# A change to a kernel

A Trainium2 kernel in raw Bass. Each change is traced through the code before it is run; then its result is given, and at the end why.

## The inputs

The reference program's inputs, by name, type and shape:

~~~text
x: float32 [8, 128, 256]
ctx_2048: float32 [8, 128, 256]
mask_BxS2_bk0: bool [8, 128]
L0_attn_W_attn: float32 [256, 768]
L0_attn_W_proj: float32 [256, 256]
L0_attn_lambda_q1: float32 [256]
L0_attn_lambda_k1: float32 [256]
L0_attn_lambda_q2: float32 [256]
L0_attn_lambda_k2: float32 [256]
L0_xattn_W_fc: float32 [256, 256]
L0_xattn_b_fc: float32 [256]
L0_xattn_W_q: float32 [256, 256]
L0_xattn_b_q: float32 [256]
L0_xattn_W_k: float32 [256, 256]
L0_xattn_b_k: float32 [256]
L0_xattn_W_v: float32 [256, 256, 1, 1]
L0_xattn_b_v: float32 [256]
L0_ffn_ln1_w: float32 [256]
L0_ffn_ln2_w: float32 [256]
L0_ffn_kv_d_w: float32 [256, 64]
L0_ffn_q_d_w: float32 [256, 64]
L0_ffn_k_u_w: float32 [64, 128]
L0_ffn_v_u_w: float32 [64, 256]
L0_ffn_q_u_w: float32 [64, 128]
L0_ffn_rope_k_w: float32 [256, 128]
L0_ffn_rope_q_w: float32 [64, 128]
L0_ffn_o_w: float32 [256, 256]
L0_ffn_sh_gate: float32 [256, 128]
L0_ffn_sh_up: float32 [256, 128]
L0_ffn_sh_down: float32 [128, 256]
L0_ffn_r_gate: float32 [7, 256, 128]
L0_ffn_r_up: float32 [7, 256, 128]
L0_ffn_r_down: float32 [7, 128, 256]
L0_ffn_router_w: float32 [256, 7]
L0_ffn_router_b: float32 [7]
L1_attn_Wq: float32 [256, 256]
L1_attn_Wk: float32 [256, 256]
L1_attn_Wv: float32 [256, 256]
L1_attn_Wo: float32 [256, 256]
L1_attn_gamma: float32 [16]
L1_attn_beta: float32 [16]
L1_ffn_router_w: float32 [64, 256]
L1_ffn_gate_up_proj: float32 [64, 128, 256]
L1_ffn_down_proj: float32 [64, 256, 64]
L1_ffn_shared_gate_w: float32 [64, 256]
L1_ffn_shared_up_w: float32 [64, 256]
L1_ffn_shared_down_w: float32 [256, 64]
L1_ffn_shared_expert_gate_w: float32 [1, 256]
~~~

## The kernel

This version passes the check below. Parts that the changes do not touch are left out, as marked.

~~~python
from contextlib import ExitStack
import numpy as np
import concourse.bass as bass
from concourse import mybir
F32 = mybir.dt.float32
BF16 = mybir.dt.bfloat16
F32R = mybir.dt.float32r
I32 = mybir.dt.int32
U8 = mybir.dt.uint8
ALU = mybir.AluOpType
ACT = mybir.ActivationFunctionType
AX_X = mybir.AxisListType.X
P = 128
NB = 8
D = 256
KC = D // P
NH = 16
HD = D // NH
EPS = 1e-5
NEG = -1e30
LAT = 64
RD = 8
E0, E1 = 8, 65
BLK = 768
HIGH = -4096
OUT0 = 0.8
C_ID, C_TRI, C_NEG, C_COS, C_SIN, C_MASK, C_SEL, C_R = 0, 128, 256, 384, 512, 640, 644, 646
C_END = 646 + 16
WEIGHTS = {
# ... lines 30 to 36 left out
ROWS = {"lam": 4 * D, "bv": D, "rb": E0, "gb": 2 * HD}
class Phase:
    total = {}
    def __init__(self, name, fires, turns=NB):
        self.name, self.fires = name, fires
        self.base = dict(Phase.total)
        for s, n in fires.items():
            Phase.total[s] = Phase.total.get(s, 0) + n * turns
def build(nc, t_in, out):
# ... lines 46 to 54 left out
    MLA0 = Phase("mla0", dict(soft, rms_e=1, rms_p=1, xc0=1, lat_ps=1, lat_sb=1, rot_ps=1, rope_a=1, rope_b=1, k_sb=1, q_sb=1,
                              hsq=1, hms=1, hpw=1, hn=1, xh=1, **proj))
    ROUTE0 = Phase("route0", dict(common, ht_m=1, ht_h=1, ht=1, lg_ps=1, lg_sb=1))
    RULE0 = Phase("rule0", dict(lg_e=1, r1=1, r2=1, r3=8, r4=1, r5=1, r6=1, cb=1, cbt_ps=2, cbt_sb=2), turns=1)
    MOE0 = Phase("moe0", dict(bst=8, bag=8, bve=2, bpw=2, x_out=8), turns=1)
    ATTN1 = Phase("attn1", dict(attn, **norm, fm_g=1, fm_b=1, fm_s=1, fm_c=1, fm_q=1, fm_v=1, fm_e=1, fm_p=1, fm_r=1, fm_y=1, yt_ps=1,
                                k_a=1, qk_a=1, sub=2, exp=2, ze=1, **proj))
    XATTN1 = Phase("xattn1", dict(common, s_ps=1, mxr=1, mx=1, exp=1, pt_ps=1, pt_a=1, pr_ps=1, rec=1, rv=1,
                                  z_sb=1, bst=1, bag=1, bve=1, bpw=1, x_out=1))
    ROUTE1 = Phase("route1", dict(common, ht_m=1, ht_h=1, ht=1, lg_ps=1, lg_sb=1))
# ... lines 65 to 67 left out
    with ctx:
        def sb(name, shape, dt=F32):
            return ctx.enter_context(nc.sbuf_tensor(name, shape, dt))
        def sem(name):
            return ctx.enter_context(nc.semaphore(name))
        X = sb("X", [P, NB, D])
        H = sb("H", [P, NB, D])
        CTX = sb("CTX", [P, NB, D])
        CTXT = sb("CTXT", [P, KC, NB, P])
        HTh, HTl = sb("HTh", [P, KC, NB, P], F32R), sb("HTl", [P, KC, NB, P], F32R)
        xm = sb("xm", [P, KC, P])
        VA = sb("VA", [P, NB, NH, HD + 1])
        W = {n: sb(n, [P, c]) for n, c in WEIGHTS.items()}
        R = {n: sb("row_" + n, [P, c]) for n, c in ROWS.items()}
        CONST = sb("CONST", [P, C_END])
        MKU = sb("MKU", [P, NB * P // 4], mybir.dt.int32)
        MK = sb("MK", [P, NB, P])
        MKN = sb("MKN", [P, NB, P], BF16)
        VALID = sb("VALID", [P, NB])
# ... lines 87 to 102 left out
        SM = sb("SM", [P, NH, P])
        PR = sb("PR", [P, NH, P])
        PT = sb("PT", [P, NH, P])
# ... lines 106 to 109 left out
        O = sb("O", [P, D])
        OT = sb("OT", [P, KC, P])
# ... lines 112 to 137 left out
        def lent(buf, k, n):
            return buf[:, :, :].rearrange("p h t -> p (h t)")[:, k * n:k * n + n]
        wb = [lent(PR, k, NB * P) for k in range(2)]
        sil, hid0 = [lent(SM, k, 512) for k in (0, 1)], [lent(SM, k, 512) for k in (2, 3)]
# ... lines 142 to 147 left out
        S = ctx.enter_context(nc.psum_tensor("S", [P, 2048], F32))
        T = [ctx.enter_context(nc.psum_tensor(f"T{k}", [P, 512], F32)) for k in range(2)]
        M = ctx.enter_context(nc.psum_tensor("M", [P, 512], F32))
        OB = ctx.enter_context(nc.psum_tensor("OB", [P, 512], F32))
        N_INIT = 19
        HALVES = (slice(0, 64), slice(64, P))
        ident = CONST[:, C_ID:C_ID + P]
# ... lines 155 to 161 left out
        s_cbd, s_out = [sem("s_cbd0"), sem("s_cbd1")], sem("s_out")
        s_blk = [sem("s_blk0"), sem("s_blk1")]
        s_wb = [sem("s_wb0"), sem("s_wb1")]
        s_bm, s_bh, s_bl = sem("s_bm"), sem("s_bh"), sem("s_bl")
        s_hm, s_hh, s_hl = sem("s_hm"), sem("s_hh"), sem("s_hl")
        s_gu, s_sil, s_h0, s_hid, s_dn = sem("s_gu"), sem("s_sil"), sem("s_h0"), sem("s_hid"), sem("s_dn")
        WGROUP = {"w0_qk": "a", "w0_v": "a", "w0_o": "a", "wx_fc": "b", "wx_q": "b", "wx_k": "b", "wx_v": "b",
                  "cols": "b", "wm_lat": "c", "wm_kx": "c", "wm_kr": "c", "wm_up": "c", "wm_qr": "c", "wm_o": "c",
                  "w_rt0": "d", "w1_qk": "e", "w1_v": "e", "w1_o": "e", "w_rt1": "e"}
        NW = {g: 16 * sum(1 for v in WGROUP.values() if v == g) for g in "abcde"}
        def wait(eng, ph, s, i, k=0, past=False):
            per = ph.fires.get(s, 0)
            if per == 0 and (k or not (isinstance(i, int) or past)):
                return
            if per == 0:
                i = 0
            v = ph.base.get(s, 0) + per * i + k
            if isinstance(v, int) and v <= 0:
                return
            eng.wait_ge(sems[s], v)
        s_apart = {"dve": sem("s_apart_dve"), "pool": sem("s_apart_pool"), "act": sem("s_apart_act")}
        def apart(eng, who):
            eng.sem_inc(s_apart[who], 1)
        def at(buf, i):
            return buf[:, i, :] if isinstance(i, int) else buf[:, bass.ds(i, 1), :]
        def logits(i):
            return M[:, 256:512] if isinstance(i, int) and i == 0 else OB
        def wv(n, k=KC):
            return W[n][:, :].rearrange("p (k n) -> p k n", k=k)
        def col(c):
            return W["cols"][:, c:c + 1]
        XT_SCALE = {"mla0": 0, "route0": 2}
        QB, KB, FB = 4, 6, 8
        D0 = nc.dram_tensor("route0_w", (E0, NB * P), F32, kind="Internal").ap()
        D1 = nc.dram_tensor("route1_w", (E1, NB * P), F32, kind="Internal").ap()
        block = ctx.enter_context(nc.Block())
        MOES = {
            "moe0": dict(ph=MOE0, prev=ROUTE0, rule=RULE0, w=t_in["blocks0"], dram=D0, cols=E0, n=8, scale=0.125, u0=0, dmas=1),
            "moe1": dict(ph=MOE1, prev=ROUTE1, rule=RULE1, w=t_in["blocks1"], dram=D1, cols=E1, n=33, scale=1.0, u0=16, dmas=2),
        }
        BEFORE = {"moe0": 0, "moe1": MOES["moe0"]["n"] // 2 * MOES["moe0"]["dmas"]}
        def spread_in(name, k):
            m = MOES[name]
            return (BEFORE[name] + m["dmas"] * k) * 16 if isinstance(k, int) else k * (16 * m["dmas"]) + 16 * BEFORE[name]
        def landed(name, k):
            k0 = MOES[name]["u0"] // 4
            return (k0 + k) * 16 if isinstance(k, int) else k * 16 + 16 * k0
        @block.sync
        def _(sp):
            sp.dma_start(CONST[:, :], t_in["consts"]).then_inc(s_cst, 16)
            sp.dma_start(X[:, 0:2, :], t_in["x"].rearrange("b t d -> t b d")[:, 0:2, :]).then_inc(s_x0, 16)
            def weights(g):
                for n, gg in WGROUP.items():
                    if gg == g:
                        sp.dma_start(W[n][:, :], t_in[n]).then_inc(s_w[g], 16)
            weights("a")
            for n in ROWS:
                sp.dma_start(R[n][:, :], t_in["row_" + n].to_broadcast([P, ROWS[n]])).then_inc(s_row, 16)
            sp.dma_start(X[:, 2:NB, :], t_in["x"].rearrange("b t d -> t b d")[:, 2:NB, :]).then_inc(s_x1, 16)
            weights("b")
            sp.dma_start(CTXT[:, :, :, :].rearrange("p k b t -> p k (b t)"),
                         t_in["ctxT"].rearrange("(k p) n -> p k n", p=P)).then_inc(s_ctxt, 16)
            weights("c")
            weights("d")
            weights("e")
            sp.dma_start(CTX[:, :, :], t_in["ctx"].rearrange("b t d -> t b d")).then_inc(s_ctx, 16)
            sp.dma_start(MKU[:, :], t_in["mask"].to_broadcast([P, NB * P // 4])).then_inc(s_mk, 16)
            def moe(name, which):
                m = MOES[name]
                dr, u0, n_blocks = m["dram"], m["u0"], m["n"]
                def load_w(n, slot):
                    src = m["w"][n] if isinstance(n, int) else m["w"][bass.ds(n, 1), :, :]
                    sp.dma_start(blk[slot][:, :], src).then_inc(s_blk[slot], 16)
                def load_b(n, slot):
                    def spread(e, p0, np_):
                        row = dr[e:e + 1, :] if isinstance(e, int) else dr[bass.ds(e, 1), :]
                        sp.dma_start(wb[slot][p0:p0 + np_, :], row.to_broadcast([np_, NB * P])).then_inc(s_wb[slot], 16)
                    first = isinstance(n, int) and n == 0
                    if which == 0:
                        spread(E0 - 1 if first else n - 1, 0, P)
                    else:
                        spread(E1 - 1 if first else n * 2 - 2, 0, 64)
                        spread(E1 - 1 if first else n * 2 - 1, 64, 64)
                if which == 1:
                    sp.wait_ge(s_bh, u0 // 2)
                    sp.wait_ge(s_bl, u0 // 2)
                    sp.wait_ge(s_hid, u0)
                load_w(0, 0)
                load_w(1, 1)
                wait(sp, m["rule"], "cbt_sb", 0, 2)
                sp.dma_start(dr.rearrange("e (b t) -> e b t", b=NB), cbT[0:m["cols"], :, :]).then_inc(s_cbd[which], 16)
                sp.wait_ge(s_cbd[which], 16)
                load_b(0, 0)
                load_b(1, 1)
                def reload(n, slot, split, used):
                    sp.wait_ge(s_bm, split)
                    sp.wait_ge(s_bl, split)
                    load_w(n, slot)
                    sp.wait_ge(s_hid, used)
                    load_b(n, slot)
                with sp.Fori(0, (n_blocks - 2) // 2) as j:
                    for k in range(2):
                        reload(j * 2 + (2 + k), k, j * 2 + (u0 // 2 + 1 + k), j * 4 + (u0 + 2 + 2 * k))
                if n_blocks % 2:
                    reload(n_blocks - 1, 0, u0 // 2 + n_blocks - 2, u0 + 2 * (n_blocks - 2))
            moe("moe0", 0)
            moe("moe1", 1)
            for i in range(0, NB, 2):
                wait(sp, MOE1, "x_out", 0, i + 2)
                sp.dma_start(out.rearrange("b t d -> t b d")[:, i:i + 2, :], X[:, i:i + 2, :]).then_inc(s_out, 16)
            sp.wait_ge(s_out, 16 * (NB // 2))
        def blocks(eng, m, split, unit, early=False):
            u0, n_blocks = m["u0"], m["n"]
            def block(n, u, slot, k, nxt):
                if nxt and early:
                    split(*nxt)
                unit(0, u, slot, k)
                if nxt and not early:
                    split(*nxt)
                unit(1, u + 1, slot, k)
# ... lines 282 to 285 left out
            for n in range(2 * ((n_blocks - 2) // 2) + 1, n_blocks):
                nxt = (n + 1, (n + 1) % 2, (n + 1) // 2 + 1) if n + 1 < n_blocks else None
                block(n, u0 + 2 * n, n % 2, n // 2 + 1, nxt)
        def walk(turn, eng, start=None, rule=None, experts=None, last=None):
            for name, chain in (("moe0", [ATTN0, XATTN0, MLA0, ROUTE0]), ("moe1", [ATTN1, XATTN1, ROUTE1])):
                turn(None, None, (chain[0], 0), None)
                for n, ph in enumerate(chain):
                    prev, nxt = (chain[n - 1] if n else None), (chain[n + 1] if n + 1 < len(chain) else None)
                    turn((ph, 0), (prev, NB - 1) if prev else None, (ph, 1), (prev, NB - 2) if prev else None)
                    turn((ph, 1), (ph, 0), (ph, 2), (prev, NB - 1) if prev else None)
                    with eng.Fori(2, NB - 1) as i:
                        turn((ph, i), (ph, i - 1), (ph, i + 1), (ph, i - 2))
                    turn((ph, NB - 1), (ph, NB - 2), (nxt, 0) if nxt else None, (ph, NB - 3))
                m = MOES[name]
                if start is not None:
                    start(m)
                if rule is not None:
                    rule(m["rule"])
                if experts is not None:
                    experts(m, name)
                if last is not None:
                    last(m["ph"])
        @block.gpsimd
        def _(pool):
# ... lines 310 to 313 left out
            for j in range(6):
                pool.memset(mr8[:, :, 2 + j:3 + j], -2.0 - j).then_inc(s_pinit, 1)
            pool.memset(cbs0[:, :, E0 - 1:E0], 1.0).then_inc(s_pinit, 1)
            pool.memset(stat[:, :, :, :], 0.0).then_inc(s_pinit, 1)
            pool.wait_ge(s_cst, 16)
            pool.wait_ge(s_pinit, N_INIT)
            def power(ph, i, s_in, s_out_, out_, in_, n=1):
                wait(pool, ph, s_in, i, 1)
                pool.tensor_tensor(out_, in_, neghalf[:, 0:n], ALU.pow).then_inc(sems[s_out_], 1)
            def a0(ph, i):
                if "rms_p" in ph.fires:
                    power(ph, i, "rms_e", "rms_p", rms[:, 2:3], rms[:, 1:2])
            def a1(ph, i, old):
# ... lines 327 to 333 left out
                if ph in (ATTN1, XATTN1):
                    return
                wait(pool, ph, "k_sb" if ph is MLA0 else "k_a", i, 1)
                masked(ph, i, 0)
                if old and ph in (ATTN0, XATTN0):
                    d2(*old)
                masked(ph, i, 1)
            def e(ph, i):
                if ph is XATTN0:
                    if isinstance(i, int) and i == 0:
                        pool.wait_ge(s_row, 16 * len(ROWS))
                    wait(pool, ph, "xcur", i, 1)
                    wait(pool, ATTN0, "x_out", i, 1)
                    apart(pool, "pool")
                    pool.tensor_tensor(at(X, i), at(X, i), R["bv"][:, :], ALU.add).then_inc(sems["xbv"], 1)
            def d2(ph, i):
                if "bve" in ph.fires:
                    power(ph, i, "bve", "bpw", rstd[:, :], bve[:, :])
                if ph is MLA0:
                    power(ph, i, "hms", "hpw", hrm[:, 2:3], hrm[:, 1:2])
                    wait(pool, ph, "hpw", i, 1)
                    apart(pool, "pool")
                    pool.tensor_tensor(at(H, i), z[:, :], hrm[:, 2:3].to_broadcast([P, D]), ALU.mult).then_inc(sems["hn"], 1)
            def masked(ph, i, c):
                if c == 0:
                    wait(pool, ph, "s_ps", i)
                pool.tensor_tensor(
                    mv[:, c, :, :], raw[:, c, :].unsqueeze(1).to_broadcast([P, 4, P]),
                    CONST[:, C_MASK:C_MASK + 4].unsqueeze(2).to_broadcast([P, 4, P]),
                    ALU.mult).then_inc(sems["mv_sb"], 1)
            def y(ph, i):
                if ph is ATTN1:
                    wait(pool, ph, "k_a", i, 1)
                    masked(ph, i, 0)
                    masked(ph, i, 1)
            def splitter(m):
                b0 = m["u0"] // 2
                def split(n, slot, k):
                    pool.wait_ge(s_bm, n + (b0 + 1))
                    if not isinstance(n, int) or n + b0 >= 2:
                        pool.wait_ge(s_dn, n * 2 + (2 * b0 - 2))
                    pool.tensor_tensor(blkl[slot][:, :], blk[slot][:, :], blkm[:, :], ALU.subtract).then_inc(s_bl, 1)
                return split
            def start(m):
                splitter(m)(0, 0, 1)
            def experts(m, name):
                blocks(pool, m, splitter(m), lambda *a: None)
            def last(ph):
                for h in range(2):
                    wait(pool, ph, "bve", 0, h + 1)
                    pool.tensor_tensor(rstd8[:, 4 * h:4 * h + 4], bve8[:, 4 * h:4 * h + 4], neghalf[:, 0:4],
                                       ALU.pow).then_inc(sems["bpw"], 1)
            def turn(now, before, after, old):
                if old and not (now and now[0] in (ATTN0, XATTN0)):
                    d2(*old)
                if now:
                    a1(*now, old)
                    y(*now)
                if after:
                    a0(*after)
                    e(*after)
# ... lines 395 to 406 left out
                        act.wait_ge(sems["x_out"], MOE0.base["x_out"] + 1 + i)
# ... lines 408 to 411 left out
            def tokens(ph, i):
                wait_src(ph, i)
                wait(act, ph, "xt_ps", i)
                if "rms_e" in ph.fires:
                    wait(act, ph, "rms_e", i)
                    apart(act, "act")
                    act.activation(junk_a[:, :], at(X, i), ACT.Square,
                                   accum_out=rms[:, 0:1]).then_inc(sems["xc0"], 1)
                else:
                    apart(act, "act")
                    act.activation(xcur[:, :], at(H if ph is ROUTE0 else X, i), ACT.Copy).then_inc(sems["xcur"], 1)
            def scaled(ph, i):
                if "rms_e" in ph.fires:
                    wait(act, ph, "rms_p", i, 1)
                    apart(act, "act")
                    act.activation(xcur[:, :], at(X, i), ACT.Copy,
                                   scale=rms[:, 2:3]).then_inc(sems["xcur"], 1)
# ... lines 429 to 496 left out
            def values(ph, i):
                if ph in (ROUTE0, ROUTE1):
                    wait(act, ph, "ht_m", i, 1)
                    dst = HTh[:, :, i, :] if isinstance(i, int) else HTh[:, :, bass.ds(i, 1), :]
                    apart(act, "act")
                    act.activation(dst, xm[:, :, :], ACT.Copy).then_inc(sems["ht_h"], 1)
                    return
                if "v_ps" not in ph.fires:
                    return
                wait(act, ph, "v_ps", i, 1)
                dst = VA[:, i, :, 0:HD] if isinstance(i, int) else VA[:, bass.ds(i, 1), :, 0:HD]
                act.activation(dst, M[:, 256:512].rearrange("p (h d) -> p h d", h=NH), ACT.Copy).then_inc(sems["va_sb"], 1)
            def y(ph, i):
                if ph is ATTN1:
                    t1 = T[1][:, :].rearrange("p (k t) -> p k t", t=P)
                    wait(act, ph, "yt_ps", i, 1)
                    wait(act, ph, "mv_sb", i)
                    wait(act, ph, "s_ps", i)
                    act.activation(raw[:, :, :], t1[:, 0:KC, :], ACT.Copy).then_inc(sems["k_a"], 1)
                    for r_, rows in enumerate(HALVES):
                        ins = act.activation(stat[rows, :, r_, :], t1[rows, KC:2 * KC, :], ACT.Copy)
                    ins.then_inc(sems["qk_a"], 1)
# ... lines 519 to 524 left out
                    act.activation(PR[:, 0, :], S[:, 0:P], ACT.Exp, scale=1.0 / 16, bias=mxm[:, 1:2], accum_out=recm[:, 0:1]).then_inc(sems["exp"], 1)
# ... lines 526 to 530 left out
                    act.activation(PT[:, hs, :], SM[:, hs, :], ACT.Square, scale=0.25).then_inc(sems["exp"], 1)
# ... lines 532 to 534 left out
                                   scale=1.0 if ph is ATTN0 else 0.25).then_inc(sems["exp"], 1)
            def root(ph, i):
                if ph is ATTN1:
                    wait(act, ph, "fm_e", i, 1)
                    act.activation(fms[:, 3, :], fms[:, 2, :], ACT.Sqrt).then_inc(sems["fm_p"], 1)
# ... lines 540 to 553 left out
            def d1(ph, i):
                if "ot_ps" in ph.fires:
                    wait(act, ph, "ot_ps", i, 1)
                    act.activation(OT[:, :, :], M[:, 0:D], ACT.Copy).then_inc(sems["ot_sb"], 1)
# ... lines 558 to 571 left out
            def splitter(m):
                b0 = m["u0"] // 2
                def split(n, slot, k):
                    act.wait_ge(s_bm, n + (b0 + 1))
                    if not isinstance(n, int) or n + b0 >= 2:
                        act.wait_ge(s_dn, n * 2 + (2 * b0 - 2))
                    act.activation(blkh[slot][:, :], blkm[:, :], ACT.Copy).then_inc(s_bh, 1)
                return split
            def start(m):
                splitter(m)(0, 0, 1)
            def experts(m, name):
                def high(half, u):
                    act.wait_ge(s_hm, u + 1)
                    if not isinstance(u, int) or u >= 2:
                        act.wait_ge(s_dn, u - 1)
                    act.activation(hidh[half][:, :], hidm[half][:, :], ACT.Copy).then_inc(s_hh, 1)
                def unit(half, u, slot, k):
                    act.wait_ge(s_gu, u + 1)
                    if not isinstance(u, int) or u >= 2:
                        act.wait_ge(s_hid, u - 1)
                    act.activation(sil[half][:, :], T[half][:, :], ACT.Silu).then_inc(s_sil, 1)
                    high(half, u)
# ... lines 594 to 624 left out
        def _(dve):
# ... lines 626 to 644 left out
            def a0(ph, i):
                if "rms_e" in ph.fires:
                    wait(dve, ph, "xc0", i, 1)
                    wait(dve, ph, "rms_p", i)
                    dve.tensor_scalar(rms[:, 1:2], rms[:, 0:1], 1.0 / D, EPS, ALU.mult, ALU.add).then_inc(sems["rms_e"], 1)
            def reference_features(ph, i):
                if ph is XATTN0:
                    wait(dve, ph, "rn_ps", i, 1)
                    wait(dve, ph, "xbv", i, 1)
                    dve.tensor_tensor(at(X, i), M[:, 0:D], at(X, i), ALU.add).then_inc(sems["x_ref"], 1)
# ... lines 655 to 685 left out
                def g(c_):
                    return R["gb"][:, c_ * HD:c_ * HD + HD].unsqueeze(1).to_broadcast([P, 2 * NH, HD])
                def per_head(k):
                    return fms[:, k, :].unsqueeze(2).to_broadcast([P, 2 * NH, HD])
# ... lines 690 to 711 left out
            def rule(ph):
                if ph is RULE0:
                    rule0(ph)
                else:
                    rule1(ph)
# ... lines 717 to 737 left out
            def rule1(ph):
# ... lines 739 to 751 left out
                wait(dve, ph, "r4", 0, 1)
                dve.tensor_tensor(es[:, :, :], ex[:, :, 0:64], sel[:, :, :], ALU.mult).then_inc(sems["r5"], 1)
                wait(dve, ph, "r5", 0, 1)
                dve.reciprocal(cbs1[:, :, 64], rsm[:, 2, :])
# ... lines 756 to 759 left out
                dve.tensor_tensor(cbs1[:, :, 0:64], es[:, :, :], rsm[:, 1, :].unsqueeze(2).to_broadcast([P, NB, 64]),
                                  ALU.mult).then_inc(sems["cb"], 1)
            def b(ph, i, h, after):
                if ph in (ROUTE0, ROUTE1):
                    return
                if ph is XATTN1:
                    if h:
                        return
                    if isinstance(i, int) and i == 0:
                        wait(dve, ph, "sub", i)
                    wait(dve, ph, "s_ps", i, 1)
                    wait(dve, ph, "exp", i)
                    dve.tensor_reduce(mxm[:, 0:1], S[:, 0:P], AX_X, ALU.max).then_inc(sems["mxr"], 1)
                    wait(dve, ph, "mxr", i, 1)
                    dve.tensor_scalar(mxm[:, 1:2], mxm[:, 0:1], -1.0 / 16, None, ALU.mult).then_inc(sems["mx"], 1)
                    return
                hs = slice(8 * h, 8 * h + 8)
                s_in = S[:, 1024 * h:1024 * h + 1024].rearrange("p (h t) -> p h t", h=8)
                wait(dve, ph, "s_ps", i, h + 1)
                if ph is ATTN1:
                    wait(dve, ph, "exp", i)
                    dve.tensor_tensor(SM[:, hs, :], s_in, tri.unsqueeze(1).to_broadcast([P, 8, P]),
                                      ALU.mult).then_inc(sems["sub"], 1)
                    return
                dve.tensor_reduce(mx[:, hs], s_in, AX_X, ALU.max).then_inc(sems["mx"], 1)
                if h and after:
                    reference_features(*after)
                wait(dve, ph, "mx", i, h + 1)
                wait(dve, ph, "exp", i)
                dve.tensor_tensor(SM[:, hs, :], s_in, mx[:, hs].unsqueeze(2).to_broadcast([P, 8, P]),
                                  ALU.subtract).then_inc(sems["sub"], 1)
            def c(ph, i, part):
                if ph in (ROUTE0, ROUTE1):
                    return
                if ph is XATTN1:
                    if part:
                        return
                    wait(dve, ph, "exp", i, 1)
                    wait(dve, ph, "z_sb", i)
                    dve.reciprocal(recm[:, 1:2], recm[:, 0:1]).then_inc(sems["rec"], 1)
                    wait(dve, ph, "rec", i, 1)
                    v = VALID[:, i:i + 1] if isinstance(i, int) else VALID[:, bass.ds(i, 1)]
                    dve.tensor_tensor(recm[:, 2:3], recm[:, 1:2], v, ALU.mult).then_inc(sems["rv"], 1)
                    return
                if part == 0:
# ... lines 805 to 811 left out
                if ph is ATTN1:
                    dve.tensor_scalar(mx[:, :], den, EPS, None, ALU.add).then_inc(sems["ze"], 1)
                    wait(dve, ph, "ze", i, 1)
                    den = mx[:, :]
# ... lines 816 to 818 left out
                dve.tensor_tensor(O[:, :].rearrange("p (h d) -> p h d", h=NH), ob[:, :, 0:HD],
                                  rec[:, :].unsqueeze(2).to_broadcast([P, NH, HD]), ALU.mult).then_inc(sems["o_sb"], 1)
            def layernorm(ph, i):
                wait(dve, ph, "z_sb", i, 1)
                dve.bn_stats(bst[:, :], z[:, :]).then_inc(sems["bst"], 1)
                wait(dve, ph, "bst", i, 1)
                apart(dve, "dve")
                dve.bn_aggr(bag[:, :], bst[:, :]).then_inc(sems["bag"], 1)
                wait(dve, ph, "bag", i, 1)
                dve.tensor_scalar(bve[:, :], bag[:, 1:2], EPS, None, ALU.add).then_inc(sems["bve"], 1)
                wait(dve, ph, "bpw", i, 1)
                dve.tensor_scalar(at(X, i), z[:, :], bag[:, 0:1], rstd[:, 0:1], ALU.subtract, ALU.mult).then_inc(sems["x_out"], 1)
            def d2(ph, i):
                if ph in (ROUTE0, ROUTE1):
                    return
                wait(dve, ph, "x_out", i)
                if ph is XATTN0:
                    wait(dve, ph, "o_sb", i, 1)
                    dve.tensor_tensor(z[:, :], O[:, :], at(X, i), ALU.add).then_inc(sems["z_sb"], 1)
                elif ph is XATTN1:
                    wait(dve, ph, "pr_ps", i, 1)
                    wait(dve, ph, "rv", i, 1)
                    dve.scalar_tensor_tensor(z[:, :], in0=OB[:, 0:D], scalar=recm[:, 2:3], in1=at(X, i),
                                             op0=ALU.mult, op1=ALU.add).then_inc(sems["z_sb"], 1)
                elif ph is ATTN0:
                    wait(dve, ph, "pr_ps", i, 1)
                    dve.scalar_tensor_tensor(z[:, :], in0=OB[:, 0:D], scalar=OUT0, in1=at(X, i),
                                             op0=ALU.mult, op1=ALU.add).then_inc(sems["z_sb"], 1)
                elif ph is MLA0:
                    wait(dve, ph, "pr_ps", i, 1)
                    wait(dve, ph, "hn", i)
                    dve.tensor_tensor(z[:, :], OB[:, 0:D], at(X, i), ALU.add).then_inc(sems["z_sb"], 1)
                    wait(dve, ph, "z_sb", i, 1)
                    dve.tensor_tensor(at(X, i), z[:, :], at(X, i), ALU.add).then_inc(sems["xh"], 1)
                    dve.tensor_tensor_reduce(out=junk[:, :], in0=z[:, :], in1=z[:, :], scale=1.0, scalar=0.0,
                                             op0=ALU.mult, op1=ALU.add, accum_out=hrm[:, 0:1]).then_inc(sems["hsq"], 1)
                    wait(dve, ph, "hsq", i, 1)
                    dve.tensor_scalar(hrm[:, 1:2], hrm[:, 0:1], 1.0 / D, EPS, ALU.mult, ALU.add).then_inc(sems["hms"], 1)
                    return
                else:
                    wait(dve, ph, "pr_ps", i, 1)
                    dve.tensor_tensor(z[:, :], OB[:, 0:D], at(X, i), ALU.add).then_inc(sems["z_sb"], 1)
                layernorm(ph, i)
            def splitter(m):
                b0 = m["u0"] // 2
                def split(n, slot, k):
                    dve.wait_ge(s_blk[slot], landed(m["ph"].name, k))
                    if not isinstance(n, int) or n + b0 >= 1:
                        dve.wait_ge(s_bh, n + b0)
                        dve.wait_ge(s_bl, n + b0)
                    dve.tensor_scalar(blkm[:, :].bitcast(I32), blk[slot][:, :].bitcast(I32), HIGH, None,
                                      ALU.bitwise_and).then_inc(s_bm, 1)
                return split
            def start(m):
                splitter(m)(0, 0, 1)
            def experts(m, name):
                ub = [M, OB]
                def unit(half, u, slot, k):
                    later = not isinstance(u, int) or u >= 2
                    dve.wait_ge(s_gu, u + 1)
                    dve.wait_ge(s_wb[slot], spread_in(name, k))
                    if later:
                        dve.wait_ge(s_hid, u - 1)
                    dve.scalar_tensor_tensor(hid0[half][:, :], in0=ub[half][:, :], scalar=m["scale"],
                                             in1=wb[slot][:, 512 * half:512 * half + 512],
                                             op0=ALU.mult, op1=ALU.mult).then_inc(s_h0, 1)
                    dve.wait_ge(s_h0, u + 1)
                    dve.wait_ge(s_sil, u + 1)
                    if later:
                        dve.wait_ge(s_hl, u - 1)
                    dve.tensor_tensor(hid[half][:, :], hid0[half][:, :], sil[half][:, :], ALU.mult).then_inc(s_hid, 1)
                    dve.wait_ge(s_hid, u + 1)
                    if later:
                        dve.wait_ge(s_hh, u - 1)
                    dve.tensor_scalar(hidm[half][:, :].bitcast(I32), hid[half][:, :].bitcast(I32), HIGH, None,
                                      ALU.bitwise_and).then_inc(s_hm, 1)
                    dve.wait_ge(s_hm, u + 1)
                    if later:
                        dve.wait_ge(s_dn, u - 1)
                    dve.tensor_tensor(hidl[half][:, :], hid[half][:, :], hidm[half][:, :], ALU.subtract).then_inc(s_hl, 1)
                blocks(dve, m, splitter(m), unit, early=True)
                if name == "moe0":
                    dve.wait_ge(s_mk, 16)
                    dve.tensor_copy(MK[:, :, :].rearrange("p b t -> p (b t)"), MKU[:, :].bitcast(U8)).then_inc(s_init, 1)
                    dve.wait_ge(s_init, 4)
                    dve.tensor_reduce(VALID[:, :], MK[:, :, :], AX_X, ALU.max)
                    dve.tensor_scalar(MKN[:, :, :], MK[:, :, :], -NEG, NEG, ALU.mult, ALU.add).then_inc(s_mk2, 1)
            def last(ph):
                m = MOES[ph.name]
                for h in range(2):
# ... lines 909 to 914 left out
                    wait(dve, ph, "bag", 0, 4 * h + 4)
                    dve.tensor_scalar(bve8[:, 4 * h:4 * h + 4], bag8[:, 4 * h:4 * h + 4, 1], EPS, None, ALU.add).then_inc(sems["bve"], 1)
                for h in range(2):
                    wait(dve, ph, "bpw", 0, h + 1)
                    for i in range(4 * h, 4 * h + 4):
                        dve.tensor_scalar(X[:, i, :], S[:, i * D:i * D + D], bag8[:, i, 0:1], rstd8[:, i:i + 1],
                                          ALU.subtract, ALU.mult).then_inc(sems["x_out"], 1)
            def turn(now, before, after, old):
                if now:
# ... lines 924 to 946 left out
        def _(pe):
            pe.wait_ge(s_cst, 16)
            def mm(out_, lhsT, rhs, start=True, stop=True, **kw):
                return pe.matmul(out_, lhsT, rhs, start=start, stop=stop, **kw)
            def over_k(out_, lhsT, rhs):
                for k in range(KC):
                    ins = mm(out_, lhsT(k), rhs(k), start=(k == 0), stop=(k == KC - 1))
                return ins
            def a0(ph, i):
                wait(pe, ph, "xcur", i, 1)
                wait(pe, ph, "va_sb", i)
                if isinstance(i, int) and i < 2:
                    wait(pe, ph, "lg_sb", i)
                wait(pe, ph, "xt_sb", i)
                for k in range(KC):
                    ins = pe.transpose(M[:, k * P:k * P + P], xcur[:, k * P:k * P + P], ident)
                ins.then_inc(sems["xt_ps"], 1)
            def a1(ph, i):
# ... lines 965 to 970 left out
                if ph in (ROUTE0, ROUTE1):
                    n = E0 if ph is ROUTE0 else E1
                    w = wv("w_rt0" if ph is ROUTE0 else "w_rt1")
                    if first:
                        pe.wait_ge(s_w["d" if ph is ROUTE0 else "e"], NW["d" if ph is ROUTE0 else "e"])
                    if not first:
                        wait(pe, ph, "lg_sb", i)
                        wait(pe, ph, "z_sb", i, past=True)
                    over_k(logits(i)[:, 0:n], lambda k: xT[:, k, :], lambda k: w[:, k, :]).then_inc(sems["lg_ps"], 1)
                    return
                if ph is XATTN1:
                    cx = CTXT[:, :, i, :] if isinstance(i, int) else CTXT[:, :, bass.ds(i, 1), :]
                    wait(pe, ph, "exp", i)
                    if first:
                        wait(pe, ph, "sub", i)
                        pe.wait_ge(s_mk2, 1)
                    mk = MKN[:, i, :] if isinstance(i, int) else MKN[:, bass.ds(i, 1), :]
# ... lines 988 to 1058 left out
            def y(ph, i):
                if ph is ATTN1:
                    wait(pe, ph, "fm_y", i, 1)
                    y = fm1[:, :, :].rearrange("p h d -> p (h d)")
                    for c in range(4):
                        ins = pe.transpose(T[1][:, c * P:c * P + P], y[:, c * P:c * P + P], ident)
                    ins.then_inc(sems["yt_ps"], 1)
            def b(ph, i, js):
# ... lines 1067 to 1073 left out
                else:
                    wait(pe, ph, "qk_a", i, 1)
                wait(pe, ph, "sub", i)
                if ph is ATTN1 and isinstance(i, int):
                    wait(pe, MOE0, "x_out", 0, NB)
                for j in js:
                    c, r = j // 2, j % 2
# ... lines 1081 to 1086 left out
            def c(ph, i, now, part):
                if ph in (ROUTE0, ROUTE1):
                    return
                if ph is XATTN1:
                    if part:
                        return
                    wait(pe, ph, "exp", i, 1)
                    pe.transpose(T[0][:, 0:P], PR[:, 0, :], ident).then_inc(sems["pt_ps"], 1)
                    cx = CTX[:, i, :] if isinstance(i, int) else CTX[:, bass.ds(i, 1), :]
                    if isinstance(i, int):
                        pe.wait_ge(s_ctx, 16)
                    wait(pe, ph, "pt_a", i, 1)
                    wait(pe, ph, "z_sb", i)
                    mm(OB[:, 0:D], PT[:, 0, :], cx).then_inc(sems["pr_ps"], 1)
                    return
                def pv(q):
# ... lines 1103 to 1105 left out
                    if ph is ATTN1:
                        wait(pe, ph, "exp", i, q // 2 + 1)
                    else:
                        copied(q)
# ... lines 1110 to 1114 left out
                def copied(q):
                    wait(pe, ph, "pt_d" if q == 1 else "pt_a", i, (1, 1, 2, 3)[q])
                def pt(q):
                    if q % 2 == 0:
                        wait(pe, ph, "exp", i, q // 2 + 1)
                    if q < 2:
                        free(now, q)
                    else:
                        copied(q - 2)
                    for h in range(4):
                        ins = pe.transpose(T[1 - q % 2][:, h * P:h * P + P], PR[:, 4 * q + h, :], ident)
                    ins.then_inc(sems["pt_ps"], 1)
# ... lines 1127 to 1140 left out
            def free(now, q):
                if now:
                    ph, i = now
                    if q:
                        wait(pe, ph, "qk_a", i, 1)
                        wait(pe, ph, "rope_a", i, 1)
                    else:
                        wait(pe, ph, "rope_b", i, 1)
            def d1(ph, i, after):
                if "ot_ps" not in ph.fires:
                    return
                if after:
                    ph2, i2 = after
                    wait(pe, ph2, "xt_sb", i2, 1)
                    if ph2 is MLA0:
                        wait(pe, ph2, "lat_sb", i2, 1)
                    if ph2 is ATTN1:
                        wait(pe, ph2, "va_sb", i2, 1)
                wait(pe, ph, "o_sb", i, 1)
                for k in range(KC):
                    ins = pe.transpose(M[:, k * P:k * P + P], O[:, k * P:k * P + P], ident)
                ins.then_inc(sems["ot_ps"], 1)
            def d2(ph, i):
                if "ot_ps" not in ph.fires:
                    return
                w = wv({"attn0": "w0_o", "mla0": "wm_o", "attn1": "w1_o"}[ph.name])
                wait(pe, ph, "ot_sb", i, 1)
                over_k(OB[:, 0:D], lambda k: OT[:, k, :], lambda k: w[:, k, :]).then_inc(sems["pr_ps"], 1)
            def rule(ph):
                cbs = cbs0 if ph is RULE0 else cbs1
                wait(pe, ph, "cb", 0, 1)
                wait(pe, ph, "z_sb", 0, past=True)
                for i in range(NB):
                    bank = (OB, T[1])[i // 4]
                    ins = pe.transpose(bank[0:cbs.shape[2], i % 4 * P:i % 4 * P + P], cbs[:, i, :], ident)
                    if i % 4 == 3:
                        ins.then_inc(sems["cbt_ps"], 1)
            def stages(m):
                u0, ub = m["u0"], [M, OB]
                def parts3(out_, left, right, start=True, stop=True, **kw):
                    (lh, ll), (rh, rl) = left, right
                    mm(out_, lh, rl, start=start, stop=False, **kw)
                    mm(out_, lh, rh, start=False, stop=False, **kw)
                    return mm(out_, ll, rh, start=False, stop=stop, **kw)
                def gate_up(half, u, slot, n):
                    if half == 0:
                        pe.wait_ge(s_bh, n + (u0 // 2 + 1))
                        pe.wait_ge(s_bl, n + (u0 // 2 + 1))
                    if not isinstance(u, int) or u >= 2:
                        pe.wait_ge(s_sil, u - 1)
                        pe.wait_ge(s_h0, u - 1)
                    w = [b[slot][:, 0:512].rearrange("p (g k n) -> p g k n", g=2, k=KC) for b in (blkh, blkl)]
                    for g, bank in ((1, ub[half]), (0, T[half])):
                        for k in range(KC):
                            ins = parts3(bank[:, :], [w_[:, g, k, :] for w_ in w],
                                         [h_[:, k, 4 * half:4 * half + 4, :] for h_ in (HTh, HTl)],
                                         start=(k == 0), stop=(k == KC - 1))
                    ins.then_inc(s_gu, 1)
                def down(half, u, slot):
                    pe.wait_ge(s_hh, u + 1)
                    pe.wait_ge(s_hl, u + 1)
                    for t in range(4):
                        tok = 4 * half + t
                        ins = parts3(S[:, D * tok:D * tok + D], [h_[half][:, t * P:t * P + P] for h_ in (hidh, hidl)],
                                     [b[slot][:, 512:768] for b in (blkh, blkl)],
                                     start=False, stop=False, skip_group_check=True)
                    ins.then_inc(s_dn, 1)
                return gate_up, down
            def start(m):
                prev = m["prev"]
                wait(pe, m["ph"], "exp", 0)
                wait(pe, m["ph"], "sub", 0)
                if m["ph"] is MOE0:
                    wait(pe, MLA0, "xh", NB)
                else:
                    wait(pe, XATTN1, "x_out", NB)
                for j in range(4):
                    mm(S[:, 512 * j:512 * j + 512], ident, X[:, 2 * j:2 * j + 2, :], stop=False, skip_group_check=True)
                wait(pe, prev, "ht", NB)
                wait(pe, prev, "ht_h", NB)
                wait(pe, prev, "xt_sb", NB)
                wait(pe, prev, "lg_sb", NB)
                stages(m)[0](0, m["u0"], 0, 0)
            def experts(m, name):
                u0, n_blocks = m["u0"], m["n"]
                gate_up, down = stages(m)
                wait(pe, m["rule"], "cbt_sb", 0, 2)
                gate_up(1, u0 + 1, 0, 0)
                down(0, u0, 0)
                with pe.Fori(0, (n_blocks - 1) // 2) as j:
                    for k in range(4):
                        slot, half = 1 - k // 2, k % 2
                        u = j * 4 + (u0 + 2 + k)
                        gate_up(half, u, slot, j * 2 + (1 + k // 2))
                        down(1 - half, j * 4 + (u0 + 1 + k), (0, 1, 1, 0)[k])
                if n_blocks % 2 == 0:
                    u = u0 + 2 * (n_blocks - 1)
                    gate_up(0, u, 1, n_blocks - 1)
                    down(1, u - 1, 0)
# ... lines 1240 to 1267 left out
                    if now:
                        b(*now, (2, 3))
                else:
                    if now:
                        b(*now, (1,))
                    if before and before[0] is not ATTN1:
                        c(*before, now, 2)
                    if after and not router:
                        a0(*after)
                    if after and after[0] is XATTN0:
                        e(*after)
                    if now:
                        b(*now, (2,))
                    if after and after[0] is MLA0:
                        e(*after)
                    if now:
                        b(*now, (3,))
                if before:
                    if not early:
                        d1(*before, after)
                    d2(*before)
            walk(turn, pe, start, rule, experts)
def constants():
    c = np.zeros((P, C_END), np.float32)
    p, t = np.arange(P)[:, None], np.arange(P)[None, :]
    c[:, C_ID:C_ID + P] = p == t
    c[:, C_TRI:C_TRI + P] = p <= t
    c[:, C_NEG:C_NEG + P] = np.where(t > p, np.float32(NEG), np.float32(0))
    inv = np.float32(1) / np.power(np.float32(10000), np.arange(0, RD, 2, dtype=np.float32) / np.float32(RD))
    ang = np.outer(np.arange(P, dtype=np.float32), inv.astype(np.float32)).astype(np.float32)
    emb = np.concatenate([ang, ang], axis=-1).T
    for row in range(P):
        d = row % HD
        if d < RD:
            c[row, C_COS:C_COS + P] = 1
        else:
            c[row, C_COS:C_COS + P] = np.cos(emb[d - RD])
            c[row, C_SIN:C_SIN + P] = np.sin(emb[d - RD]) * (-1 if d - RD < RD // 2 else 1)
        c[row, C_MASK + row % 64 // HD] = 1
        c[row, C_SEL + (0 if d < RD else 1)] = np.float32(8 ** -0.5) if d < RD else 1
    return c
def kernel(**inputs):
    import concourse.bacc as bacc
    from concourse.bass_utils import run_bass_kernel_spmd as run
    a = {n: np.asarray(v) for n, v in inputs.items()}
    def chunks(w):
        return np.ascontiguousarray(w.reshape(-1, P, w.shape[1]).transpose(1, 0, 2).reshape(P, -1))
    def row(*vs):
        return np.ascontiguousarray(np.concatenate([v.reshape(-1) for v in vs])[None, :])
    h, d = np.arange(NH)[:, None], np.arange(HD)[None, :]
    half = HD // 2
# ... lines 1319 to 1321 left out
    swap = np.concatenate([rope[:, RD // 2:], rope[:, :RD // 2]], axis=1)
    def spread(plain, roped, order):
        src = plain if plain is not None else roped
        w = np.zeros((src.shape[0], NH, HD), np.float32)
        if plain is not None:
            w[:, :, :RD] = plain.reshape(-1, NH, RD)
        if roped is not None:
            w[:, :, RD:] = roped[:, order]
        return w.reshape(-1, D)
    kr, qr = a["L0_ffn_rope_k_w"], a["L0_ffn_rope_q_w"]
    up = np.zeros((P, 3, D), np.float32)
# ... lines 1333 to 1344 left out
    def block(gate, upw, down):
        return np.concatenate([chunks(gate), chunks(upw), down], axis=1)
# ... lines 1347 to 1376 left out
    t_in = {n: nc.dram_tensor("in_" + n, v.shape, mybir.dt.from_np(v.dtype), kind="ExternalInput").ap()
            for n, v in arrays.items()}
    out = nc.dram_tensor("out_0", (NB, P, D), F32, kind="ExternalOutput").ap()
# ... lines 1380 to 1383 left out
~~~

## The check

Each version is built for the chip and then run in the instruction-level simulator with its race detector on. The run must end, and the outputs must be finite and agree with the reference within bounds. A version can fail by a data race, a semaphore race, a deadlock, NaN or inf, wrong values, a read of memory that it has not written, or a refusal by the build. The simulator fills memory that was never written with NaN and refuses most reads of bytes that still belong to an earlier tile.

## Change 1, to the kernel above

~~~diff
--- before.py
+++ after.py
@@ -876,12 +876,15 @@
                 def unit(half, u, slot, k):
                     later = not isinstance(u, int) or u >= 2
                     dve.wait_ge(s_gu, u + 1)
-                    dve.wait_ge(s_wb[slot], spread_in(name, k))
-                    if later:
-                        dve.wait_ge(s_hid, u - 1)
-                    dve.scalar_tensor_tensor(hid0[half][:, :], in0=ub[half][:, :], scalar=m["scale"],
-                                             in1=wb[slot][:, 512 * half:512 * half + 512],
-                                             op0=ALU.mult, op1=ALU.mult).then_inc(s_h0, 1)
+                    if name == "moe0" and not later:
+                        dve.tensor_scalar(hid0[half][:, :], ub[half][:, :], m["scale"], None, ALU.mult).then_inc(s_h0, 1)
+                    else:
+                        dve.wait_ge(s_wb[slot], spread_in(name, k))
+                        if later:
+                            dve.wait_ge(s_hid, u - 1)
+                        dve.scalar_tensor_tensor(hid0[half][:, :], in0=ub[half][:, :], scalar=m["scale"],
+                                                 in1=wb[slot][:, 512 * half:512 * half + 512],
+                                                 op0=ALU.mult, op1=ALU.mult).then_inc(s_h0, 1)
                     dve.wait_ge(s_h0, u + 1)
                     dve.wait_ge(s_sil, u + 1)
                     if later:
@@ -1206,16 +1209,14 @@
                                      start=False, stop=False, skip_group_check=True)
                     ins.then_inc(s_dn, 1)
                 return gate_up, down
+            def residual(ph, j):
+                wait(pe, ph, "exp", 0)
+                wait(pe, ph, "sub", 0)
+                wait(pe, MLA0 if ph is ROUTE0 else XATTN1, "xh" if ph is ROUTE0 else "x_out", 2 * j + 2)
+                mm(S[:, 512 * j:512 * j + 512], ident, X[:, 2 * j:2 * j + 2, :], stop=False, skip_group_check=True)
             def start(m):
                 prev = m["prev"]
-                wait(pe, m["ph"], "exp", 0)
-                wait(pe, m["ph"], "sub", 0)
-                if m["ph"] is MOE0:
-                    wait(pe, MLA0, "xh", NB)
-                else:
-                    wait(pe, XATTN1, "x_out", NB)
-                for j in range(4):
-                    mm(S[:, 512 * j:512 * j + 512], ident, X[:, 2 * j:2 * j + 2, :], stop=False, skip_group_check=True)
+                residual(prev, 3)
                 wait(pe, prev, "ht", NB)
                 wait(pe, prev, "ht_h", NB)
                 wait(pe, prev, "xt_sb", NB)
@@ -1286,6 +1287,9 @@
                     if not early:
                         d1(*before, after)
                     d2(*before)
+                if now and now[0] in (ROUTE0, ROUTE1) and isinstance(now[1], int):
+                    for j in {0: (0,), 1: (1,), NB - 1: (2,)}[now[1]]:
+                        residual(now[0], j)
             walk(turn, pe, start, rule, experts)
 def constants():
     c = np.zeros((P, C_END), np.float32)
~~~

### Trace

1. The diff, in order.
 - DVE `unit`: for `moe0` with u = 0 or 1, `hid0[half]` becomes a `tensor_scalar` of `ub[half]` by `m["scale"]`. The wait on `s_wb[slot]` and the read of `wb[slot]` go; the other units keep the old branch.
 - PE `residual(ph, j)` is new: waits on `exp`, `sub` and `xh` or `x_out`, then an identity matmul of X tokens 2j, 2j+1 into bank j of S.
 - PE `start`: the four identity matmuls and their waits become `residual(prev, 3)`.
 - PE `turn`: residuals j = 0, 1, 2 are issued at the ends of router turns 0, 1 and 7.

2. Values of the new DVE branch. For block 0 with `which == 0`, `load_b` spreads row `E0 - 1` = 7 of D0. That row comes from `cbs0[:, :, 7]`, set by `pool.memset(cbs0[:, :, E0 - 1:E0], 1.0)`. Multiplying by 1.0 changes nothing, so dropping the factor keeps the value, provided `rule0` (left out) leaves column 7 alone. The operands are fp32 PSUM in, fp32 SBUF out and one immediate, the form used elsewhere as `tensor_scalar(..., None, ALU.mult)`. `s_h0` still rises once, so `s_h0 >= u + 1` keeps its count.

3. Which units take the branch? `later` is False only for integer u below 2. The first-block call lies in left-out lines of `blocks`; from the printed tail `block(n, u0 + 2 * n, n % 2, n // 2 + 1, nxt)`, block 0 has units 0 and 1, slot 0, k = 1. For `moe1`, u0 = 16, so the old branch stays.

4. Is writing `hid0` (in SM) early a hazard? DVE still waits on `s_gu >= u + 1`. The PE's first gate_up follows `residual(prev, 3)`, which waits for all earlier `exp` and `sub`, so the SM readers of MLA0 are finished. That closes the SM question.

5. PE residual, counts. ROUTE0 at turn 0, j = 0: `wait(pe, MLA0, "xh", 2)` is base + 2, which covers tokens 0 and 1. Turn 1 asks 4, turn 7 asks 6, `start` asks 8. For ROUTE1 the same numbers apply to XATTN1 `x_out`. Each matmul reads only tokens those counts cover, and the printed router code only reads X or H.

6. Is S free at router turn 0? `wait(pe, ph, "exp", 0)` with ph a router: if `exp` does not fire there, the function uses the phase's base, meaning every earlier `exp`, and likewise `sub`. For MLA0 the S readers on DVE (max, subtract) end with `sub`. For XATTN1 the readers are `mxr` and the Exp activation, and Exp follows `mx` through its bias `mxm[:, 1:2]`, so `exp` covers both. The router's b and c return at once; logits go to M or OB. Nothing else writes S in the printed router code.

7. Could these waits hang? The MLA0 token 7 scores are issued in turn (MLA0, 7), before router turn 0, and its `exp` and `sub` need no PE instruction behind the residual at the end of router turn 0. `xh` 2 belongs to tokens 0 and 1, long retired. For ROUTE1 `x_out` 2 is equally early. The dictionary has keys 0, 1 and 7, and integer turns are exactly those. No cycle appears.

8. Accumulation in S: each residual has `start=True` over one full 512-column bank, once per bank, and `down` uses `start=False`. As the Trainium skill's PSUM page says, a first matmul clears the bits of its own bank only, so splitting the four in time is harmless.

9. Now the removed wait. What did `dve.wait_ge(s_wb[slot], spread_in(name, k))` order besides the read? SP issues `load_b(0, 0)`: a DMA of row 7 over all 128 partitions of `wb[0]`, raising `s_wb[0]` to 16. Then `load_b(1, 1)`. The loop's first trip, j = 0, k = 0, calls `reload(2, 0, 1, 2)`: `s_bm >= 1`, `s_bl >= 1`, `load_w(2, 0)`, `s_hid >= 2`, then `load_b(2, 0)`, a second DMA writing all of `wb[0]` from row 1.

10. Before the change: `s_hid` reaches 2 after units 0 and 1, each of which waited for `s_wb[0] >= 16`. So SP's wait on `s_hid >= 2` implied that the first DMA had landed. After the change units 0 and 1 never wait on `s_wb[0]`. They depend on `s_gu`, `s_sil`, `s_h0`, and PE work that depends on `cbt_sb`, `s_bh`, `s_bl`. None follows completion of `load_b(0, 0)`.

11. Does anything else order the two writes? SP waits on `s_cbd[0] >= 16` before the first spread, which covers D0's write only. The second spread follows the first on the same queue, but the Trainium skill's DMA page states that two DMAs through the same engine are not ordered in their writes and that the completion semaphore is the ordering an author has. `s_wb[0]` is awaited by the DVE alone in the printed code, first at block 2 with `spread_in` = 32, after both DMAs are issued. So bytes of `wb[0]` have two writers with no order.

12. Other slots: `wb[1]`'s first load is still awaited by block 1 (value 16, units 2 and 3) before `reload(3, 1, 2, 4)` waits `s_hid >= 4`. Block 2 waits for 32, the sum of both increments, so the count itself is not met early. The trouble is confined to `wb[0]` between blocks 0 and 2.

13. Weighing. The residual hunk closes, by the `exp`, `sub` and `xh`/`x_out` waits. The DVE hunk gives right numbers for block 0 but takes away the only link from completion of the row-7 DMA to issue of the row-1 DMA on `wb[0]`. A race detector should report write against write on that buffer, whatever the actual timing; wrong values would need an unlucky landing. The forecast is a data race; the remaining doubt is whether the detector treats one queue's DMAs as ordered.

Verdict before the run: it fails with a data race (chance of passing: 12 in 100).

### Result

The version failed with a data race.

~~~text
RaceCondition: Single-core race (core 0)
WRITE(PR) without proper synchronization with prior op WRITE(PR) that updates s_wb0 to 16, but this WRITE only waited on s_wb0 >= 0. Both are SDMA packets (numbered per (queue, engine) ring, over the whole run, in the order their producers registered them): prior is packets on HWDGE queue of SP (qSPDynamicHW) engines 0,1,2,3,4,5,6,7,8,9,10,11,12,13,14,15 (#32 on engine 0); current is packets on HWDGE queue of SP (qSPDynamicHW) engines 0,1,2,3,4,5,6,7,8,9,10,11,12,13,14,15 (#35 on engine 0): same ring (engine 0), but no packet from #32 up to (not including) #35 carries DMB or WB, and a bit on t [cut]
Prior Instruction I-86 :  SP DMACopy wait:S[s_cbd0]>=16 out=[dt.float32@PR_set:[[2048, 128], [1, 1024]]] in=[dt.float32@route0_w_set+7168:[[0, 128], [1, 1024]]] queue=qSPDynamicHW mode=Copy oob_is_err=True cce_op=AluOpType.bypass single_packet=False ant_dge_precooked=True  update:S[s_wb0]+=16
Current Instruction I-115 :  SP DMACopy out=[dt.float32@PR_set:[[2048, 128], [1, 1024]], R64[SP_bcreg0_lo:SP_bcreg0_hi]] in=[dt.float32@route0_w_set:R[SP_tmp_113][[0, 128], [1, 1024]], R64[SP_bcreg0_lo:SP_bcreg0_hi]] queue=qSPDynamicHW mode=Copy oob_is_err=True cce_op=AluOpType.bypass single_packet=False ant_dge_precooked=True  update:S[s_wb0]+=16
~~~

## Trying a fix

Steps 9 to 11 found it: I-86 (#32, offset 7168 = row 7) is `load_b(0, 0)`, I-115 (#35) the loop's `load_b(2, 0)`. The message is cut after "a bit on t". SP itself must wait for `s_wb[0] >= 16` before the reload; block 0 stays free.

~~~diff
--- before.py
+++ after.py
@@ -254,4 +254,6 @@
                 load_b(0, 0)
                 load_b(1, 1)
+                if which == 0:
+                    sp.wait_ge(s_wb[0], 16)
                 def reload(n, slot, split, used):
                     sp.wait_ge(s_bm, split)
~~~

SP now sees the row-7 spread complete before it can issue the row-1 spread into `wb[0]`, and the later increment is ordered after that wait. Only `load_b(0, 0)` feeds the 16, and its own wait on `s_cbd[0]` precedes it, so no cycle arises and DVE's 32 at block 2 stands. `wb[1]` and `moe1` keep their DVE waits. The remaining risk is a fault in the early residuals, whose neighbouring turn code is partly left out. Chance of passing: 88 in 100.

The patched version passed the check.

The run confirms that waiting on `s_wb[0]` in SP cures the race; the patched version was not run on a chip. DVE's block 0 still skips its wait. The row-7 spread stays, though nothing reads it now. A wait in SP was not the only cure: leaving out that spread and lowering the later counts on `s_wb[0]` by 16 would also remove the pair of writes. Standing ahead of the loop, the new wait also holds back `load_w(2, 0)`, an overlap that the fault did not require giving up. The residual hunk passed only together with the rest.

## Why change 1 failed

The deciding rule is on the Trainium skill's DMA page: two DMAs on one queue are not ordered in their writes, and the completion semaphore is the ordering that a kernel author has. Before the change, SP's `s_hid >= 2` carried DVE's wait on `s_wb[0]` along with it, which protected the reload.

On a chip, a late row-7 write could overwrite row 1's factors for block 2. The skill page permits that order; block 2's wait for 32 covers both landings but not which lands last. Harm is possible, not run.

The trace in hindsight. The forecast was right, and for the right cause; steps 9 to 11 decided it. Step 3 rested partly on left-out lines of `blocks`, and step 2 on the unseen `rule0`. The doubt in step 13, whether the detector treats one queue's DMAs as ordered, is settled for this pair of writes: it does not. The residual hunk, closed in steps 5 to 8, stands unchanged in the patched version, so the check accepts it there.

To carry over. When a consumer's wait on a DMA is dropped, for whatever reason, check whether the DMA is still issued and whether a later access to the bytes that it writes relied on that wait, for instance through the consumer's own semaphore.
